# A change to a kernel

A Trainium2 kernel in raw Bass. Each change is traced through the code before it is run; then its result is given, and at the end why.

## The inputs

From the reference program:

~~~python
kernel_name = 'mk_seq_preln_d1_jaxref_r8_dc8236'
_drawn_inputs = setup_inputs
def setup_inputs(seed: int=0):
    np.random.seed(seed)
    _w = jnp.asarray
    def _L0_attn_setup():
        import jax, jax.numpy as jnp
        import numpy as np
        B, S, D = (8, 256, 128)
        key = jax.random.key(seed)
        kx, kw, kb = jax.random.split(key, 3)
        x = jax.random.normal(kx, (B, S, D), dtype=jnp.float32)
        W = jax.random.normal(kw, (3 * D, D), dtype=jnp.float32) * (1.0 / np.sqrt(D))
        b = jax.random.normal(kb, (3 * D,), dtype=jnp.float32) * 0.01
        return {'x': x, 'W': W, 'b': b}
    _L0_attn_in = _L0_attn_setup()
    def _L0_ffn_setup():
        import jax, jax.numpy as jnp
        import numpy as np
        EPS = 1e-08
        def _ternary_linear(x, w):
            alpha = jnp.mean(jnp.abs(w))
            w_t = jnp.sign(w) * (jnp.abs(w) > 0.5 * alpha).astype(w.dtype)
            w_q = w + jax.lax.stop_gradient(w_t - w)
            d = x.shape[-1]
            rms = jnp.sqrt(jnp.sum(x * x, axis=-1, keepdims=True)) / jnp.sqrt(jnp.asarray(d, x.dtype))
            x_norm = x / (rms + EPS)
            return jnp.einsum('bsd,fd->bsf', x_norm, w_q)
        key = jax.random.key(seed)
        k1, k2, k3 = jax.random.split(key, 3)
        d_model, d_ff = (128, 512)
        B, S = (4, 512)
        x = jax.random.normal(k1, (B, S, d_model), dtype=jnp.float32)
        w_up = jax.random.normal(k2, (d_ff, d_model), dtype=jnp.float32) * 0.02
        w_down = jax.random.normal(k3, (d_model, d_ff), dtype=jnp.float32) * 0.02
        return {'x': x, 'w_up': w_up, 'w_down': w_down}
    _L0_ffn_in = _L0_ffn_setup()
    _d = {'L0_attn_x': _L0_attn_in['x'], 'L0_attn_W': _L0_attn_in['W'], 'L0_attn_b': _L0_attn_in['b'], 'L0_ffn_w_up': _L0_ffn_in['w_up'], 'L0_ffn_w_down': _L0_ffn_in['w_down']}
    _x0 = _d['L0_attn_x']
    _d['L0_attn_x'] = jax.random.normal(jax.random.fold_in(jax.random.key(seed), 1), (8, 512, 128), dtype=_x0.dtype)
    del _x0
    return _d
def setup_inputs(seed=0):
    import zlib
    import numpy as np
    out = dict(_drawn_inputs(seed))
    spreads = {}
    factors = {'L0_attn_b': 5.28}
    for name, (base, spread) in spreads.items():
        noise = np.random.default_rng([zlib.crc32(name.encode()), seed]).standard_normal(out[name].shape)
        drawn = base * np.exp(spread * noise) if base else spread * noise
        out[name] = jnp.asarray(drawn.astype(out[name].dtype))
    for name, factor in factors.items():
        out[name] = (out[name] * factor).astype(out[name].dtype)
    return out
~~~

## The kernel

This version passes the check below. Parts that the changes do not touch are left out, as marked.

~~~python
from contextlib import ExitStack
import concourse.bass as bass
from concourse import mybir
P = 128
F32 = mybir.dt.float32
F16 = mybir.dt.float16
ALU = mybir.AluOpType
ACT = mybir.ActivationFunctionType
AX = mybir.AxisListType
LN_EPS = 1e-5
RMS_EPS = 1e-8
S_N = 2.0**12
S_W = 2.0**12
S_M = 2.0**8
S_P = 2.0**12
S_V = 2.0**8
S_H = 2.0**8
LN_S_P = 8.317766166719343
def build(nc, x_d, w_d, bcol_d, bv_d, wup_d, wdn_d, out_d):
    GROUPS, TOKENS, D = x_d.shape
    F = wup_d.shape[1]
    TILES = TOKENS // P
    FC = F // P
    P_SPLIT = TILES - 1
    H_SPLIT = FC - 1
    assert D == P and w_d.shape == (P, 3, D) and FC == 4 and TILES == 4 and GROUPS == 8
    x_v = x_d.rearrange("g (p t) d -> g p (t d)", t=TILES)
    out_v = out_d.rearrange("g (p t) d -> g p (t d)", t=TILES)
    with ExitStack() as ctx:
        def sb(name, shape, dt=F32):
            return ctx.enter_context(nc.sbuf_tensor(name, shape, dt))
        def psum(name, shape, dt=F32):
            return ctx.enter_context(nc.psum_tensor(name, shape, dt))
        def sem(name):
            return ctx.enter_context(nc.semaphore(name))
# ... lines 36 to 54 left out
        m_lo = sb("m_lo", [P, P], F16)
        wv_hi = sb("wv_hi", [P, P], F16)
        wv_lo = sb("wv_lo", [P, P], F16)
        c_hi = sb("c_hi", [P, P], F16)
        c_lo = sb("c_lo", [P, P], F16)
        c_mix = sb("c_mix", [P, P], F16)
        bv_hi = sb("bv_hi", [P, P], F16)
        bv_lo = sb("bv_lo", [P, P], F16)
        bv_mix = sb("bv_mix", [P, P], F16)
        t_gt = sb("t_gt", [P, 2, F], F16)
        t_lt = sb("t_lt", [P, 2, F], F16)
        tern = sb("tern", [P, 2, F], F16)
        tern32 = sb("tern32", [P, D])
        xs = sb("xs", [P, 2, TILES * D])
        bn = sb("bn", [P, 2, TILES, 6])
        mv = sb("mv", [P, 2, TILES, 2])
        nmean = sb("nmean", [P, 2, TILES])
        var2 = sb("var2", [P, 2, 2, TILES])
        root = sb("root", [P, 2, 2, TILES])
        epsroot = sb("epsroot", [P, 2, TILES])
        den = sb("den", [P, 2, TILES])
        rstd = sb("rstd", [P, 2, TILES])
        p_half = sb("p_half", [P, 2, TILES])
        m_half = sb("m_half", [P, TILES])
        xn = sb("xn", [P, 2, TILES * D])
        xT_hi = sb("xT_hi", [P, 2, TOKENS], F16)
        xT_lo = sb("xT_lo", [P, 2, TOKENS], F16)
        kq_hi = sb("kq_hi", [P, TOKENS], F16)
        kq_lo = sb("kq_lo", [P, TOKENS], F16)
        nmax = sb("nmax", [P, TILES])
        nbias = sb("nbias", [P, TILES])
        prob = sb("prob", [P, P_SPLIT, TOKENS])
        prob32 = sb("prob32", [P, 2, TOKENS])
        p_hi = sb("p_hi", [P, 2, P_SPLIT, TOKENS], F16)
        p_lo = sb("p_lo", [P, 2, P_SPLIT, TOKENS], F16)
        psums = sb("psums", [P, TILES])
        rsums = sb("rsums", [P, TILES])
        v_s = sb("v_s", [P, 2, TILES, D])
        v_hi = sb("v_hi", [P, 2, P_SPLIT, D], F16)
# ... lines 94 to 111 left out
        bcol_loaded = sem("bcol_loaded")
        bv_loaded = sem("bv_loaded")
        up_loaded = sem("up_loaded")
        dn_loaded = sem("dn_loaded")
        x_loaded = sem("x_loaded")
        xs_loaded = [sem("xs_loaded_even"), sem("xs_loaded_odd")]
        consts_ready = sem("consts_ready")
        ident_ready = sem("ident_ready")
        prep = sem("prep")
        pe_prep = sem("pe_prep")
        act_prep = sem("act_prep")
        rcp_ready = sem("rcp_ready")
        wsum_ready = sem("wsum_ready")
        wsum_total = sem("wsum_total")
        tern_step = sem("tern_step")
        bn_done = sem("bn_done")
        stats_ready = sem("stats_ready")
        pool_a = sem("pool_a")
        pool_b = sem("pool_b")
        den_ready = sem("den_ready")
        rstd_ready = sem("rstd_ready")
        xn_ready = sem("xn_ready")
        t_done = sem("t_done")
        xhi_ready = sem("xhi_ready")
        xlo_ready = sem("xlo_ready")
        k_done = sem("k_done")
        kqhi_ready = sem("kqhi_ready")
        kqlo_ready = sem("kqlo_ready")
        v_done = sem("v_done")
        scores_done = sem("scores_done")
        max_done = sem("max_done")
        bias_ready = sem("bias_ready")
        exp_done = sem("exp_done")
        phi_ready = sem("phi_ready")
        plo_ready = sem("plo_ready")
        rsum_ready = sem("rsum_ready")
        vs_ready = sem("vs_ready")
        vhi_ready = sem("vhi_ready")
        vlo_ready = sem("vlo_ready")
        pv_done = sem("pv_done")
        x2_ready = sem("x2_ready")
        up_done = sem("up_done")
        gelu_done = sem("gelu_done")
        hhi_act = sem("hhi_act")
        hhi_dve = sem("hhi_dve")
        hlo_ready = sem("hlo_ready")
        sq_ready = sem("sq_ready")
        sqs_ready = sem("sqs_ready")
        q_done = sem("q_done")
        meansq_ready = sem("meansq_ready")
        rms_ready = sem("rms_ready")
        rmsd_ready = sem("rmsd_ready")
        rrms_ready = sem("rrms_ready")
        down_done = sem("down_done")
        x3_ready = sem("x3_ready")
        stored = sem("stored")
        pool_gate = sem("pool_gate")
        dve_gate = sem("dve_gate")
        sp_gate = sem("sp_gate")
        EXP_SCALE, OUT_SCALE, M_SCALE, V_SCALE, T_UP, T_DN, NT_UP, NT_DN = range(8)
        A_END, B_END = GROUPS, 2 * GROUPS
        LOOPS = ((2, 6), (GROUPS + 1, GROUPS + 5))
        def after_first(g, i):
            return g >= 1 or not isinstance(i, int)
        def run_steps(eng, step):
            s = 0
            while s <= B_END:
                loop = [b for a, b in LOOPS if a == s]
                if loop:
                    with eng.Fori(0, loop[0] - s - 1, 2) as i:
                        step(s, i)
                        step(s + 1, i)
                    s = loop[0]
                else:
                    step(s, 0)
                    s += 1
        HI_ON_ACT = (0, 2)
        def h_chunk(s, c):
            return h[:, c, :] if c < H_SPLIT else h32[:, s % 2, :]
        block = ctx.enter_context(nc.Block())
        @block.sync
        def _(sp):
            sp.dma_start(xs[:, 0, :], x_v[0]).then_inc(xs_loaded[0], 16)
            sp.dma_start(w_nat[:, :, :], w_d).then_inc(w_loaded, 16)
            sp.dma_start(xs[:, 1, :], x_v[1]).then_inc(xs_loaded[1], 16)
            sp.wait_ge(dn_loaded, 16)
            sp.wait_ge(xs_loaded[1], 16)
            sp.dma_start(x[:, :, :], x_d.rearrange("g (p t) d -> p g (t d)", t=TILES)).then_inc(x_loaded, 16)
            with sp.Fori(2, GROUPS - 1, 2) as i:
                for u in range(2):
                    sp.wait_ge(xn_ready, i + u - 1)
                    sp.sem_inc(sp_gate, 1)
                    sp.dma_start(xs[:, u, :], x_v[bass.ds(i + u, 1)].rearrange("g p n -> p (g n)")
                                 ).then_inc(xs_loaded[u], 16)
            with sp.Fori(0, GROUPS - 1, 2) as i:
                for u in range(2):
                    sp.wait_ge(xn_ready, i + u + GROUPS - 1)
                    sp.sem_inc(sp_gate, 1)
                    sp.wait_ge(x2_ready, i + u + 1)
                    sp.sem_inc(sp_gate, 1)
                    sp.dma_start(xs[:, u, :], x[:, bass.ds(i + u, 1), :].rearrange("p g n -> p (g n)")
                                 ).then_inc(xs_loaded[u], 16)
# ... lines 214 to 219 left out
        def _(act):
# ... lines 221 to 231 left out
            def value_heads():
                act.wait_ge(bv_loaded, 32)
                nc.scalar.activation(bv_hi[:, :], b_v[:, :], ACT.Identity,
                                     scale=scl[:, V_SCALE:V_SCALE + 1])
                nc.scalar.activation(wv_hi[:, :], w_nat[:, 2, :], ACT.Identity,
                                     scale=scl[:, V_SCALE:V_SCALE + 1]).then_inc(act_prep, 1)
            def x_head(n, i):
                act.wait_ge(t_done, n + 1 + i)
                nc.scalar.copy(xT_hi[:, n % 2, :], psT[:, :]).then_inc(xhi_ready, 1)
            def kq_head(n, i):
                act.wait_ge(k_done, n + 1 + i)
                nc.scalar.mul(kq_hi[:, :], psT[:, :], 1.0 / (S_N * S_M)).then_inc(kqhi_ready, 1)
            def exp(s, i, j):
                act.wait_ge(bias_ready, 2 * (s + i) + j // 2 + 1)
                if s >= 1 and j < P_SPLIT:
                    act.wait_ge(plo_ready, P_SPLIT * (s - 1 + i) + j + 1)
                    if j == 0:
                        act.wait_ge(rsum_ready, s + i)
                out = prob[:, j, :] if j < P_SPLIT else prob32[:, s % 2, :]
                nc.scalar.activation(out, psS[j][:, :], ACT.Exp, bias=nbias[:, j:j + 1],
                                     scale=scl[:, EXP_SCALE:EXP_SCALE + 1],
                                     accum_out=psums[:, j:j + 1]).then_inc(exp_done, 1)
            def p_head(s, i, j):
                act.wait_ge(exp_done, 4 * (s + i) + j + 1)
                nc.scalar.copy(p_hi[:, s % 2, j, :], prob[:, j, :]).then_inc(phi_ready, 1)
            def v_head(s, i):
                act.wait_ge(vs_ready, s + 1 + i)
                nc.scalar.copy(v_hi[:, s % 2, :, :], v_s[:, s % 2, 0:P_SPLIT, :]).then_inc(vhi_ready, 1)
            def gelu(s, i, c):
                g = s - GROUPS
                act.wait_ge(up_done, 4 * (g + i) + c + 1)
                if g >= 1 and c < H_SPLIT:
                    act.wait_ge(hlo_ready, H_SPLIT * (g - 1 + i) + c + 1)
                nc.scalar.activation(h_chunk(s, c), psS[c][:, :], ACT.Gelu, scale=1.0 / S_N).then_inc(gelu_done, 1)
            def h_head_and_square(s, i, c):
                g = s - GROUPS
                act.wait_ge(gelu_done, 4 * (g + i) + c + 1)
                if c in HI_ON_ACT:
                    nc.scalar.mul(h_hi[:, s % 2, c, :], h[:, c, :], S_H).then_inc(hhi_act, 1)
                if g >= 1 and c % 2 == 0:
                    act.wait_ge(sqs_ready, 2 * (g - 1 + i) + c // 2 + 1)
                nc.scalar.square(sq[:, c, :], h_chunk(s, c)).then_inc(sq_ready, 1)
            def step(s, i):
                if s == 0:
                    x_head(0, 0)
                    value_heads()
                    kq_head(0, 0)
                if s + 1 < B_END:
                    x_head(s + 1, i)
                if s < A_END:
                    exp(s, i, 0)
                    exp(s, i, 1)
                    if s + 1 < A_END:
                        kq_head(s + 1, i)
                    p_head(s, i, 0)
                    exp(s, i, 2)
                    p_head(s, i, 1)
                    exp(s, i, 3)
                    p_head(s, i, 2)
                    v_head(s, i)
                elif s < B_END:
                    gelu(s, i, 0)
                    for c in range(1, FC):
                        gelu(s, i, c)
                        h_head_and_square(s, i, c - 1)
                    h_head_and_square(s, i, FC - 1)
            run_steps(act, step)
        @block.gpsimd
        def _(pool):
            nc.gpsimd.memset(b_v[:, :], 0.0).then_inc(consts_ready, 1)
            nc.gpsimd.memset(p_half[:, :, :], 0.5)
            nc.gpsimd.memset(m_half[:, :], -0.5).then_inc(pool_b, 1)
            nc.gpsimd.memset(ident[:, :], 0.0).then_inc(pool_a, 1)
            pool.wait_ge(pool_a, 1)
            nc.gpsimd.affine_select(out=ident[:, :], in_=ident[:, :], compare_op=ALU.not_equal, fill=1.0,
                                    base=0, pattern=[[-1, P]], channel_multiplier=1).then_inc(ident_ready, 1)
            pool.wait_ge(pool_b, 1)
            def normalise(n, i):
                u = n % 2
                attn = n < GROUPS
                pool.wait_ge(stats_ready, n + 1 + i)
                pool.sem_inc(pool_gate, 1)
                mean = mv[:, u, :, 0]
                var = mv[:, u, :, 1]
                nc.gpsimd.tensor_scalar(nmean[:, u, :], mean, -1.0, 1.0, ALU.mult, ALU.mult)
                if attn:
                    nc.gpsimd.tensor_scalar(var2[:, u, 0, :], var, LN_EPS, S_N**-2, ALU.add,
                                            ALU.mult).then_inc(pool_a, 1)
                    pool.wait_ge(pool_a, n + 2 + i)
                    nc.gpsimd.tensor_tensor(rstd[:, u, :], var2[:, u, 0, :], m_half[:, :],
                                            ALU.pow).then_inc(pool_b, 1)
                else:
                    nc.gpsimd.tensor_scalar(var2[:, u, 0, :], var, 1.0, 1.0, ALU.mult, ALU.mult)
                    nc.gpsimd.tensor_scalar(var2[:, u, 1, :], var, LN_EPS, 1.0, ALU.add,
                                            ALU.mult).then_inc(pool_a, 1)
                    pool.wait_ge(pool_a, n + 2 + i)
                    nc.gpsimd.tensor_tensor(root[:, u, :, :], var2[:, u, :, :], p_half[:, :, :],
                                            ALU.pow).then_inc(pool_b, 1)
                    pool.wait_ge(pool_b, n + 2 + i)
                    pool.sem_inc(pool_gate, 1)
                    nc.gpsimd.tensor_scalar(epsroot[:, u, :], root[:, u, 1, :], RMS_EPS / S_N, 1.0,
                                            ALU.mult, ALU.mult)
                    nc.gpsimd.tensor_scalar(den[:, u, :], root[:, u, 0, :], 1.0 / S_N, 1.0,
                                            ALU.mult, ALU.mult).then_inc(den_ready, 1)
                if attn:
                    apply_norm(n, i)
            def apply_norm(n, i):
                u = n % 2
                if n >= 2:
                    pool.wait_ge(t_done, n - 1 + i)
                if n >= GROUPS:
                    pool.wait_ge(rstd_ready, n - GROUPS + 1 + i)
                else:
                    pool.wait_ge(pool_b, n + 2 + i)
                pool.sem_inc(pool_gate, 1)
                for t in range(TILES):
                    last = nc.gpsimd.tensor_scalar(xn[:, u, t * D:(t + 1) * D], xs[:, u, t * D:(t + 1) * D],
                                                   nmean[:, u, t:t + 1], rstd[:, u, t:t + 1], ALU.add, ALU.mult)
                last.then_inc(xn_ready, 1)
            def p_rest(s, i, j):
                pool.wait_ge(phi_ready, P_SPLIT * (s + i) + j + 1)
                nc.gpsimd.tensor_tensor(p_lo[:, s % 2, j, :], prob[:, j, :], p_hi[:, s % 2, j, :],
                                        ALU.subtract).then_inc(plo_ready, 1)
            def add_squares(s, i, k):
                g = s - GROUPS
                pool.wait_ge(sq_ready, 4 * (g + i) + 2 * k + 2)
                if g >= 1 and k == 0:
                    pool.wait_ge(q_done, g + i)
                nc.gpsimd.tensor_tensor(sqs[:, k, :], sq[:, 2 * k, :], sq[:, 2 * k + 1, :],
                                        ALU.add).then_inc(sqs_ready, 1)
            def root_meansq(s, i):
                g = s - GROUPS
                pool.wait_ge(meansq_ready, g + 2 + i)
                nc.gpsimd.tensor_tensor(rms[:, :], meansq[:, :], p_half[:, 0, :], ALU.pow).then_inc(rms_ready, 1)
            def step(s, i):
                if s == 0:
                    normalise(0, 0)
                    normalise(1, 0)
                if s + 2 < B_END:
                    normalise(s + 2, i)
                if s < A_END:
                    p_rest(s, i, 0)
                    p_rest(s, i, 1)
                    if GROUPS <= s + 2:
                        apply_norm(s + 2, i)
                    p_rest(s, i, 2)
                elif s < B_END:
                    if s > A_END:
                        root_meansq(s - 1, i)
                    add_squares(s, i, 0)
                    if s + 2 < B_END:
                        apply_norm(s + 2, i)
                    add_squares(s, i, 1)
                else:
                    root_meansq(s - 1, i)
            run_steps(pool, step)
        @block.vector
        def _(dve):
            def x_at(n, i):
                slot = n % GROUPS
                if isinstance(i, int):
                    return x[:, slot + i, :]
                return x[:, bass.ds(slot + i, 1), :].rearrange("p a n -> p (a n)")
            def token_stats(n, i):
                u = n % 2
                dve.wait_ge(xs_loaded[u], 16 * (n // 2) + 16 + 8 * i)
                for t in range(TILES):
                    last = nc.vector.bn_stats(bn[:, u, t, :], xs[:, u, t * D:(t + 1) * D])
                last.then_inc(bn_done, 1)
            def combine_stats(n, i):
                u = n % 2
                if n >= 2:
                    dve.wait_ge(xn_ready, n - 1 + i)
                dve.wait_ge(bn_done, n + 1 + i)
                dve.sem_inc(dve_gate, 1)
                for t in range(TILES):
                    last = nc.vector.bn_aggr(mv[:, u, t, :], bn[:, u, t, :])
                last.then_inc(stats_ready, 1)
            def stats(n, i):
                token_stats(n, i)
                combine_stats(n, i)
            def x_rest(n, i):
                dve.wait_ge(xhi_ready, n + 1 + i)
                nc.vector.scalar_tensor_tensor(out=xT_lo[:, n % 2, :], in0=psT[:, :], scalar=1.0,
                                               in1=xT_hi[:, n % 2, :], op0=ALU.mult,
                                               op1=ALU.subtract).then_inc(xlo_ready, 1)
            dve.sem_inc(meansq_ready, 1)
            dve.sem_inc(rms_ready, 1)
            dve.sem_inc(x3_ready, 1)
            nc.vector.memset(part[:, :], 0.0)
            nc.vector.memset(bk_sel[:, :], 0.0)
            nc.vector.memset(ones[:, :], 1.0)
            nc.vector.memset(c_mix[:, :], 0.0)
            nc.vector.memset(bv_mix[:, :], 0.0).then_inc(prep, 1)
            nc.vector.memset(big[:, :], S_N)
            dve.wait_ge(prep, 1)
            dve.wait_ge(bcol_loaded, 16)
            nc.vector.tensor_scalar(b_abs[:, :], b_col[:, :], -1.0, None, ALU.mult)
            nc.vector.tensor_copy(bk_sel[:, 0:1], b_col[:, 1:2])
            nc.vector.tensor_copy(bk_sel[:, 64:65], b_col[:, 1:2]).then_inc(prep, 1)
            dve.wait_ge(prep, 2)
            nc.vector.tensor_tensor(b_abs[:, :], b_abs[:, :], b_col[:, :], ALU.max)
            token_stats(0, 0)
            dve.wait_ge(w_loaded, 16)
            nc.vector.tensor_reduce(part[:, 0:3], w_nat[:, :, :], AX.X, ALU.max,
                                    apply_absolute_value=True).then_inc(prep, 1)
            combine_stats(0, 0)
            dve.wait_ge(prep, 3)
            nc.vector.tensor_tensor(part[:, 0:3], part[:, 0:3], b_abs[:, :], ALU.max).then_inc(prep, 1)
            token_stats(1, 0)
            dve.wait_ge(pe_prep, 1)
            nc.vector.reduce_max(mcol[:, :], psW[:, 0:P], AX.X).then_inc(prep, 1)
            combine_stats(1, 0)
            dve.wait_ge(prep, 5)
            nc.vector.tensor_scalar(diag[:, 0:3], ident[:, 0:3], mcol[:, 0:1], None, ALU.mult).then_inc(prep, 1)
            dve.wait_ge(pe_prep, 2)
            nc.vector.tensor_scalar(tot[:, 0:3], psW[:, P:P + 3], 1e-30, None, ALU.max).then_inc(prep, 1)
            dve.wait_ge(prep, 7)
            nc.vector.reciprocal(rcp[:, 0:3], tot[:, 0:3]).then_inc(rcp_ready, 1)
            nc.vector.tensor_scalar(scl[:, EXP_SCALE:EXP_SCALE + 1], tot[:, 0:1], tot[:, 1:2],
                                    1.0 / (D * S_N), ALU.mult, ALU.mult)
            nc.vector.tensor_scalar(scl[:, OUT_SCALE:OUT_SCALE + 1], tot[:, 2:3], 1.0 / (S_P * S_V), None,
                                    ALU.mult)
            dve.wait_ge(rcp_ready, 1)
            nc.vector.tensor_scalar(scl[:, M_SCALE:M_SCALE + 1], rcp[:, 0:1], rcp[:, 1:2], S_M, ALU.mult, ALU.mult)
            nc.vector.tensor_scalar(scl[:, V_SCALE:V_SCALE + 1], rcp[:, 2:3], S_W, None,
                                    ALU.mult).then_inc(prep, 1)
            dve.wait_ge(prep, 8)
            dve.wait_ge(act_prep, 1)
            nc.vector.scalar_tensor_tensor(out=m_lo[:, :], in0=psS[0][:, 0:P], scalar=scl[:, M_SCALE:M_SCALE + 1],
                                           in1=m_hi[:, :], op0=ALU.mult, op1=ALU.subtract)
            nc.vector.scalar_tensor_tensor(out=c_mix[64:65, :], in0=psS[0][64:65, P:2 * P],
                                           scalar=scl[64:65, M_SCALE:M_SCALE + 1],
                                           in1=c_hi[64:65, :], op0=ALU.mult, op1=ALU.subtract)
            nc.vector.tensor_copy(c_mix[0:1, :], c_hi[0:1, :]).then_inc(prep, 1)
            x_rest(0, 0)
            token_stats(2, 0)
            dve.wait_ge(act_prep, 2)
            nc.vector.scalar_tensor_tensor(out=bv_mix[64:65, :], in0=b_v[64:65, :],
                                           scalar=scl[64:65, V_SCALE:V_SCALE + 1],
                                           in1=bv_hi[64:65, :], op0=ALU.mult, op1=ALU.subtract)
            nc.vector.tensor_copy(bv_mix[0:1, :], bv_hi[0:1, :])
            nc.vector.scalar_tensor_tensor(out=wv_lo[:, :], in0=w_nat[:, 2, :],
                                           scalar=scl[:, V_SCALE:V_SCALE + 1],
                                           in1=wv_hi[:, :], op0=ALU.mult, op1=ALU.subtract).then_inc(prep, 1)
            def weight_sums():
                dve.wait_ge(up_loaded, 16)
                nc.vector.tensor_reduce(wsum[:, 0:1], ffn_w[:, 0, :], AX.X, ALU.add, apply_absolute_value=True)
                dve.wait_ge(dn_loaded, 16)
                nc.vector.tensor_reduce(wsum[:, 1:2], ffn_w[:, 1, :], AX.X,
                                        ALU.add, apply_absolute_value=True).then_inc(wsum_ready, 1)
            def ternary_weights():
                dve.wait_ge(wsum_total, 1)
                nc.vector.tensor_scalar(scl[:, T_UP:T_DN + 1], psQ[:, 0:2], 0.5 / (F * D), None, ALU.mult)
                nc.vector.tensor_scalar(scl[:, NT_UP:NT_DN + 1], psQ[:, 0:2], -0.5 / (F * D), None,
                                        ALU.mult).then_inc(tern_step, 1)
                dve.wait_ge(tern_step, 1)
                for k in range(2):
                    src = ffn_w[:, k, :]
                    nc.vector.tensor_scalar(t_gt[:, k, :], src, scl[:, T_UP + k:T_UP + k + 1], None, ALU.is_gt)
                    last = nc.vector.tensor_scalar(t_lt[:, k, :], src, scl[:, NT_UP + k:NT_UP + k + 1], None,
                                                   ALU.is_lt)
                last.then_inc(tern_step, 1)
# ... lines 495 to 497 left out
                dve.wait_ge(tern_step, 3)
                nc.vector.tensor_scalar(tern32[:, :], tern[:, 1, H_SPLIT * D:FC * D], S_H, None,
                                        ALU.mult).then_inc(tern_step, 1)
            def kq_rest(n, i):
                dve.wait_ge(kqhi_ready, n + 1 + i)
                nc.vector.scalar_tensor_tensor(out=kq_lo[:, :], in0=psT[:, :], scalar=1.0 / (S_N * S_M),
                                               in1=kq_hi[:, :], op0=ALU.mult,
                                               op1=ALU.subtract).then_inc(kqlo_ready, 1)
            def maximum(s, i, j):
                n = 4 * (s + i) + j + 1
                dve.wait_ge(scores_done, n)
                nc.vector.tensor_reduce(nmax[:, j:j + 1], psS[j][:, :], AX.X, ALU.max,
                                        negate=True).then_inc(max_done, 1)
            def exp_bias(s, i, k):
                dve.wait_ge(max_done, 4 * (s + i) + 2 * k + 2)
                nc.vector.tensor_scalar(nbias[:, 2 * k:2 * k + 2], nmax[:, 2 * k:2 * k + 2], scl[:, EXP_SCALE:EXP_SCALE + 1],
                                        LN_S_P, ALU.mult, ALU.add).then_inc(bias_ready, 1)
            def divide_values(s, i):
                dve.wait_ge(exp_done, 4 * (s + i) + 4)
                nc.vector.reciprocal(rsums[:, :], psums[:, :]).then_inc(rsum_ready, 1)
                dve.wait_ge(rsum_ready, s + 1 + i)
                dve.wait_ge(v_done, s + 1 + i)
                nc.vector.scalar_tensor_tensor(
                    out=v_s[:, s % 2, :, :], in0=psV[:, :, :], scalar=S_V * S_P / (S_N * S_W),
                    in1=rsums[:, :].unsqueeze(2).to_broadcast([P, TILES, D]),
                    op0=ALU.mult, op1=ALU.mult).then_inc(vs_ready, 1)
            def v_rest(s, i):
                dve.wait_ge(vhi_ready, s + 1 + i)
                nc.vector.tensor_tensor(v_lo[:, s % 2, :, :], v_s[:, s % 2, 0:P_SPLIT, :], v_hi[:, s % 2, :, :],
                                        ALU.subtract).then_inc(vlo_ready, 1)
            def add_attention(s, i):
                if s == 0:
                    dve.wait_ge(x_loaded, 16)
                dve.wait_ge(pv_done, s + 1 + i)
                xg = x_at(s, i)
                nc.vector.scalar_tensor_tensor(out=xg, in0=psO[:, :, :].rearrange("p t d -> p (t d)"),
                                               scalar=scl[:, OUT_SCALE:OUT_SCALE + 1], in1=xg,
                                               op0=ALU.mult, op1=ALU.add).then_inc(x2_ready, 1)
            def norm_reciprocal(n, i):
                u = n % 2
                dve.wait_ge(den_ready, n - GROUPS + 1 + i)
                nc.vector.tensor_tensor(den[:, u, :], den[:, u, :], epsroot[:, u, :], ALU.add).then_inc(rmsd_ready, 1)
                dve.wait_ge(rmsd_ready, n - GROUPS + 1 + i)
                nc.vector.reciprocal(rstd[:, u, :], den[:, u, :]).then_inc(rstd_ready, 1)
            def h_head(s, i, c):
                g = s - GROUPS
                dve.wait_ge(gelu_done, 4 * (g + i) + c + 1)
                nc.vector.tensor_scalar(h_hi[:, s % 2, c, :], h[:, c, :], S_H, None, ALU.mult).then_inc(hhi_dve, 1)
            def h_rest(s, i, c):
                g = s - GROUPS
                if c in HI_ON_ACT:
                    dve.wait_ge(hhi_act, len(HI_ON_ACT) * (g + i) + HI_ON_ACT.index(c) + 1)
                else:
                    dve.wait_ge(hhi_dve, (H_SPLIT - len(HI_ON_ACT)) * (g + i) + c // 2 + 1)
                nc.vector.scalar_tensor_tensor(out=h_lo[:, s % 2, c, :], in0=h[:, c, :], scalar=S_H,
                                               in1=h_hi[:, s % 2, c, :], op0=ALU.mult,
                                               op1=ALU.subtract).then_inc(hlo_ready, 1)
            def mean_square(s, i):
                g = s - GROUPS
                dve.wait_ge(q_done, g + 1 + i)
                if after_first(g, i):
                    dve.wait_ge(rms_ready, g + i + 1)
                nc.vector.tensor_scalar(meansq[:, :], psQ[:, 0:TILES], 1.0 / F, None, ALU.mult).then_inc(meansq_ready, 1)
            def rms_reciprocal(s, i):
                g = s - GROUPS
                dve.wait_ge(rms_ready, g + 2 + i)
                nc.vector.tensor_scalar(rmsd[:, :], rms[:, :], RMS_EPS, S_H, ALU.add, ALU.mult).then_inc(rrms_ready, 1)
                dve.wait_ge(rrms_ready, 2 * (g + i) + 1)
                nc.vector.reciprocal(rrms[:, :], rmsd[:, :]).then_inc(rrms_ready, 1)
            def add_ffn(s, i):
                g = s - GROUPS
                dve.wait_ge(rrms_ready, 2 * (g + i) + 2)
                dve.wait_ge(down_done, g + 1 + i)
                xg = x_at(s, i)
                for t in range(TILES):
                    last = nc.vector.scalar_tensor_tensor(
                        out=xg[:, t * D:(t + 1) * D], in0=psO[:, t, :], scalar=rrms[:, t:t + 1],
                        in1=xg[:, t * D:(t + 1) * D], op0=ALU.mult, op1=ALU.add)
                last.then_inc(x3_ready, 1)
            def step(s, i):
                if s == 0:
                    kq_rest(0, 0)
                    combine_stats(2, 0)
                if s + 1 < B_END:
                    x_rest(s + 1, i)
                if s < A_END:
                    maximum(s, i, 0)
                    maximum(s, i, 1)
                    exp_bias(s, i, 0)
                    maximum(s, i, 2)
                    maximum(s, i, 3)
                    exp_bias(s, i, 1)
                    if s + 2 >= GROUPS:
                        norm_reciprocal(s + 2, i)
                    token_stats(s + 3, i)
                    if s + 1 < A_END:
                        kq_rest(s + 1, i)
                    divide_values(s, i)
                    combine_stats(s + 3, i)
                    v_rest(s, i)
                    if s >= 1:
                        add_attention(s - 1, i)
                    if s == 0:
                        weight_sums()
                    if s == 1:
                        ternary_weights()
                elif s < B_END:
                    if s == A_END:
                        add_attention(A_END - 1, 0)
                    if s + 3 < B_END:
                        token_stats(s + 3, i)
                    h_rest(s, i, 0)
                    if s + 3 < B_END:
                        combine_stats(s + 3, i)
                    if s > A_END:
                        mean_square(s - 1, i)
                    if s + 2 < B_END:
                        norm_reciprocal(s + 2, i)
                    h_head(s, i, 1)
                    h_rest(s, i, 1)
                    if s > A_END:
                        rms_reciprocal(s - 1, i)
                    h_rest(s, i, 2)
                    if s > A_END:
                        add_ffn(s - 1, i)
                else:
                    mean_square(s - 1, i)
                    rms_reciprocal(s - 1, i)
                    add_ffn(s - 1, i)
            run_steps(dve, step)
        @block.tensor
        def _(pe):
            pe.wait_ge(prep, 4)
            pe.wait_ge(ident_ready, 1)
            nc.tensor.transpose(psW[:, 0:P], part[:, :], ident[:, :]).then_inc(pe_prep, 1)
            nc.tensor.matmul(psS[0][:, 0:P], w_nat[:, 1, :], w_nat[:, 0, :], start=True, stop=True)
            nc.tensor.matmul(psS[0][:, P:2 * P], bk_sel[:, :], w_nat[:, 0, :], start=True, stop=True)
            pe.wait_ge(prep, 6)
            nc.tensor.matmul(psW[:, P:P + 3], ones[:, :], diag[:, 0:3], start=True, stop=True).then_inc(pe_prep, 1)
            def transposes(n, i):
                pe.wait_ge(xn_ready, n + 1 + i)
                if n >= 1:
                    pe.wait_ge(xlo_ready, n + i)
                    if n <= GROUPS:
                        pe.wait_ge(kqlo_ready, n + i)
                for t in range(TILES):
                    last = nc.tensor.transpose(psT[:, t * P:(t + 1) * P], xn[:, n % 2, t * D:(t + 1) * D],
                                               ident[:, :])
                last.then_inc(t_done, 1)
            def project_keys(n, i):
                pe.wait_ge(xlo_ready, n + 1 + i)
                nc.tensor.matmul(psT[:, :], m_hi[:, :], xT_hi[:, n % 2, :], start=True, stop=False)
                nc.tensor.matmul(psT[:, :], m_hi[:, :], xT_lo[:, n % 2, :], start=False, stop=False)
                nc.tensor.matmul(psT[:, :], m_lo[:, :], xT_hi[:, n % 2, :], start=False, stop=False)
                nc.tensor.matmul(psT[:, :], c_mix[:, :], big[:, :], start=False, stop=True).then_inc(k_done, 1)
            def project_values(n, i):
                if n >= 1:
                    pe.wait_ge(vs_ready, n + i)
                for t in range(TILES):
                    hi = xT_hi[:, n % 2, t * P:(t + 1) * P]
                    lo = xT_lo[:, n % 2, t * P:(t + 1) * P]
                    nc.tensor.matmul(psV[:, t, :], hi, wv_hi[:, :], start=True, stop=False)
                    nc.tensor.matmul(psV[:, t, :], hi, wv_lo[:, :], start=False, stop=False)
                    nc.tensor.matmul(psV[:, t, :], lo, wv_hi[:, :], start=False, stop=False)
                    last = nc.tensor.matmul(psV[:, t, :], big[:, 0:P], bv_mix[:, :], start=False, stop=True)
                last.then_inc(v_done, 1)
            def scores(s, i):
                pe.wait_ge(kqlo_ready, s + 1 + i)
                for j in range(TILES):
                    if s >= 1:
                        pe.wait_ge(exp_done, 4 * (s - 1 + i) + j + 1)
                    hi = kq_hi[:, j * P:(j + 1) * P]
                    lo = kq_lo[:, j * P:(j + 1) * P]
                    nc.tensor.matmul(psS[j][:, :], hi, xT_hi[:, s % 2, :], start=True, stop=False)
                    nc.tensor.matmul(psS[j][:, :], hi, xT_lo[:, s % 2, :], start=False, stop=False)
                    nc.tensor.matmul(psS[j][:, :], lo, xT_hi[:, s % 2, :], start=False,
                                     stop=True).then_inc(scores_done, 1)
# ... lines 675 to 691 left out
            def project_up(s, i):
                g = s - GROUPS
                pe.wait_ge(xlo_ready, s + 1 + i)
                for c in range(FC):
                    if g >= 1:
                        pe.wait_ge(gelu_done, 4 * (g - 1 + i) + c + 1)
                    else:
                        pe.wait_ge(exp_done, 4 * (A_END - 1) + c + 1)
                    w = tern[:, 0, c * P:(c + 1) * P]
                    nc.tensor.matmul(psS[c][:, :], w, xT_hi[:, s % 2, :], start=True, stop=False)
                    nc.tensor.matmul(psS[c][:, :], w, xT_lo[:, s % 2, :], start=False,
                                     stop=True).then_inc(up_done, 1)
            def sum_squares(s, i):
                g = s - GROUPS
                pe.wait_ge(sqs_ready, 2 * (g + i) + 2)
                if after_first(g, i):
                    pe.wait_ge(meansq_ready, g + i + 1)
                for t in range(TILES):
                    nc.tensor.matmul(psQ[:, t:t + 1], sqs[:, 0, t * P:(t + 1) * P], ones[:, 0:1],
                                     start=True, stop=False)
                    last = nc.tensor.matmul(psQ[:, t:t + 1], sqs[:, 1, t * P:(t + 1) * P], ones[:, 0:1],
                                            start=False, stop=True)
                last.then_inc(q_done, 1)
# ... lines 715 to 732 left out
            def step(s, i):
                if s == 0:
                    transposes(0, 0)
                    pe.wait_ge(prep, 9)
                    project_keys(0, 0)
                if s + 1 < B_END:
                    transposes(s + 1, i)
                if s < A_END:
                    scores(s, i)
                    if s == 0:
                        pe.wait_ge(prep, 10)
                    project_values(s, i)
                    if s + 1 < A_END:
                        project_keys(s + 1, i)
                    if s >= 1:
                        weigh_values(s - 1, i)
                    if s == 0:
                        pe.wait_ge(wsum_ready, 1)
                        nc.tensor.matmul(psQ[:, 0:2], ones[:, :], wsum[:, :], start=True,
                                         stop=True).then_inc(wsum_total, 1)
                else:
                    if s == A_END:
                        weigh_values(A_END - 1, 0)
                        pe.wait_ge(tern_step, 4)
                    if s < B_END:
                        project_up(s, i)
                    if s > A_END:
                        sum_squares(s - 1, i)
                        project_down(s - 1, i)
            run_steps(pe, step)
def kernel(L0_attn_x, L0_attn_W, L0_attn_b, L0_ffn_w_up, L0_ffn_w_down):
# ... lines 764 to 780 left out
    args = [nc.dram_tensor(f"in_{name}", a.shape, mybir.dt.from_np(a.dtype), kind="ExternalInput").ap()
            for name, a in arrays.items()]
    out = nc.dram_tensor("out", x.shape, F32, kind="ExternalOutput").ap()
# ... lines 784 to 787 left out
~~~

## The check

Each version is built for the chip and then run in the instruction-level simulator with its race detector on. The run must end, and the outputs must be finite and agree with the reference within bounds. A version can fail by a data race, a semaphore race, a deadlock, NaN or inf, wrong values, a read of memory that it has not written, or a refusal by the build. The simulator fills memory that was never written with NaN and refuses most reads of bytes that still belong to an earlier tile.

## Change 1, to the kernel above

~~~diff
--- before.py
+++ after.py
@@ -71,7 +71,6 @@
         nmean = sb("nmean", [P, 2, TILES])
         var2 = sb("var2", [P, 2, 2, TILES])
         root = sb("root", [P, 2, 2, TILES])
-        epsroot = sb("epsroot", [P, 2, TILES])
         den = sb("den", [P, 2, TILES])
         rstd = sb("rstd", [P, 2, TILES])
         p_half = sb("p_half", [P, 2, TILES])
@@ -128,6 +127,8 @@
         stats_ready = sem("stats_ready")
         pool_a = sem("pool_a")
         pool_b = sem("pool_b")
+        norm_stats = sem("norm_stats")
+        root_ready = sem("root_ready")
         den_ready = sem("den_ready")
         rstd_ready = sem("rstd_ready")
         xn_ready = sem("xn_ready")
@@ -160,7 +161,6 @@
         q_done = sem("q_done")
         meansq_ready = sem("meansq_ready")
         rms_ready = sem("rms_ready")
-        rmsd_ready = sem("rmsd_ready")
         rrms_ready = sem("rrms_ready")
         down_done = sem("down_done")
         x3_ready = sem("x3_ready")
@@ -185,6 +185,7 @@
                 else:
                     step(s, 0)
                     s += 1
+        FFN_POOL = "nr01"
         HI_ON_ACT = (0, 2)
         def h_chunk(s, c):
             return h[:, c, :] if c < H_SPLIT else h32[:, s % 2, :]
@@ -306,35 +307,15 @@
             nc.gpsimd.affine_select(out=ident[:, :], in_=ident[:, :], compare_op=ALU.not_equal, fill=1.0,
                                     base=0, pattern=[[-1, P]], channel_multiplier=1).then_inc(ident_ready, 1)
             pool.wait_ge(pool_b, 1)
-            def normalise(n, i):
+            def roots(n, i):
                 u = n % 2
-                attn = n < GROUPS
-                pool.wait_ge(stats_ready, n + 1 + i)
-                pool.sem_inc(pool_gate, 1)
-                mean = mv[:, u, :, 0]
-                var = mv[:, u, :, 1]
-                nc.gpsimd.tensor_scalar(nmean[:, u, :], mean, -1.0, 1.0, ALU.mult, ALU.mult)
-                if attn:
-                    nc.gpsimd.tensor_scalar(var2[:, u, 0, :], var, LN_EPS, S_N**-2, ALU.add,
-                                            ALU.mult).then_inc(pool_a, 1)
-                    pool.wait_ge(pool_a, n + 2 + i)
-                    nc.gpsimd.tensor_tensor(rstd[:, u, :], var2[:, u, 0, :], m_half[:, :],
+                pool.wait_ge(norm_stats, n + 1 + i)
+                if n < GROUPS:
+                    nc.gpsimd.tensor_tensor(rstd[:, u, :], var2[:, u, 1, :], m_half[:, :],
                                             ALU.pow).then_inc(pool_b, 1)
                 else:
-                    nc.gpsimd.tensor_scalar(var2[:, u, 0, :], var, 1.0, 1.0, ALU.mult, ALU.mult)
-                    nc.gpsimd.tensor_scalar(var2[:, u, 1, :], var, LN_EPS, 1.0, ALU.add,
-                                            ALU.mult).then_inc(pool_a, 1)
-                    pool.wait_ge(pool_a, n + 2 + i)
                     nc.gpsimd.tensor_tensor(root[:, u, :, :], var2[:, u, :, :], p_half[:, :, :],
-                                            ALU.pow).then_inc(pool_b, 1)
-                    pool.wait_ge(pool_b, n + 2 + i)
-                    pool.sem_inc(pool_gate, 1)
-                    nc.gpsimd.tensor_scalar(epsroot[:, u, :], root[:, u, 1, :], RMS_EPS / S_N, 1.0,
-                                            ALU.mult, ALU.mult)
-                    nc.gpsimd.tensor_scalar(den[:, u, :], root[:, u, 0, :], 1.0 / S_N, 1.0,
-                                            ALU.mult, ALU.mult).then_inc(den_ready, 1)
-                if attn:
-                    apply_norm(n, i)
+                                            ALU.pow).then_inc(root_ready, 1)
             def apply_norm(n, i):
                 u = n % 2
                 if n >= 2:
@@ -365,23 +346,27 @@
                 nc.gpsimd.tensor_tensor(rms[:, :], meansq[:, :], p_half[:, 0, :], ALU.pow).then_inc(rms_ready, 1)
             def step(s, i):
                 if s == 0:
-                    normalise(0, 0)
-                    normalise(1, 0)
+                    for n in range(2):
+                        roots(n, 0)
+                        apply_norm(n, 0)
                 if s + 2 < B_END:
-                    normalise(s + 2, i)
+                    roots(s + 2, i)
+                if s + 2 < A_END:
+                    apply_norm(s + 2, i)
                 if s < A_END:
                     p_rest(s, i, 0)
+                    if s + 2 >= A_END:
+                        apply_norm(s + 2, i)
                     p_rest(s, i, 1)
-                    if GROUPS <= s + 2:
-                        apply_norm(s + 2, i)
                     p_rest(s, i, 2)
                 elif s < B_END:
-                    if s > A_END:
-                        root_meansq(s - 1, i)
-                    add_squares(s, i, 0)
-                    if s + 2 < B_END:
-                        apply_norm(s + 2, i)
-                    add_squares(s, i, 1)
+                    for what in FFN_POOL:
+                        if what == "r" and s > A_END:
+                            root_meansq(s - 1, i)
+                        if what == "n" and s + 2 < B_END:
+                            apply_norm(s + 2, i)
+                        if what in "01":
+                            add_squares(s, i, int(what))
                 else:
                     root_meansq(s - 1, i)
             run_steps(pool, step)
@@ -407,9 +392,14 @@
                 for t in range(TILES):
                     last = nc.vector.bn_aggr(mv[:, u, t, :], bn[:, u, t, :])
                 last.then_inc(stats_ready, 1)
-            def stats(n, i):
-                token_stats(n, i)
-                combine_stats(n, i)
+            def norm_inputs(n, i):
+                u = n % 2
+                dve.wait_ge(stats_ready, n + 1 + i)
+                var = mv[:, u, :, 1]
+                nc.vector.tensor_scalar(nmean[:, u, :], mv[:, u, :, 0], -1.0, None, ALU.mult)
+                nc.vector.tensor_scalar(var2[:, u, 0, :], var, S_N**-2, None, ALU.mult)
+                nc.vector.tensor_scalar(var2[:, u, 1, :], var, LN_EPS, S_N**-2, ALU.add,
+                                        ALU.mult).then_inc(norm_stats, 1)
             def x_rest(n, i):
                 dve.wait_ge(xhi_ready, n + 1 + i)
                 nc.vector.scalar_tensor_tensor(out=xT_lo[:, n % 2, :], in0=psT[:, :], scalar=1.0,
@@ -439,11 +429,13 @@
             dve.wait_ge(prep, 3)
             nc.vector.tensor_tensor(part[:, 0:3], part[:, 0:3], b_abs[:, :], ALU.max).then_inc(prep, 1)
             token_stats(1, 0)
+            norm_inputs(0, 0)
             dve.wait_ge(pe_prep, 1)
             nc.vector.reduce_max(mcol[:, :], psW[:, 0:P], AX.X).then_inc(prep, 1)
             combine_stats(1, 0)
             dve.wait_ge(prep, 5)
             nc.vector.tensor_scalar(diag[:, 0:3], ident[:, 0:3], mcol[:, 0:1], None, ALU.mult).then_inc(prep, 1)
+            norm_inputs(1, 0)
             dve.wait_ge(pe_prep, 2)
             nc.vector.tensor_scalar(tot[:, 0:3], psW[:, P:P + 3], 1e-30, None, ALU.max).then_inc(prep, 1)
             dve.wait_ge(prep, 7)
@@ -465,7 +457,6 @@
                                            in1=c_hi[64:65, :], op0=ALU.mult, op1=ALU.subtract)
             nc.vector.tensor_copy(c_mix[0:1, :], c_hi[0:1, :]).then_inc(prep, 1)
             x_rest(0, 0)
-            token_stats(2, 0)
             dve.wait_ge(act_prep, 2)
             nc.vector.scalar_tensor_tensor(out=bv_mix[64:65, :], in0=b_v[64:65, :],
                                            scalar=scl[64:65, V_SCALE:V_SCALE + 1],
@@ -535,9 +526,11 @@
                                                op0=ALU.mult, op1=ALU.add).then_inc(x2_ready, 1)
             def norm_reciprocal(n, i):
                 u = n % 2
+                dve.wait_ge(root_ready, n - GROUPS + 1 + i)
+                nc.vector.scalar_tensor_tensor(out=den[:, u, :], in0=root[:, u, 1, :], scalar=RMS_EPS,
+                                               in1=root[:, u, 0, :], op0=ALU.mult,
+                                               op1=ALU.add).then_inc(den_ready, 1)
                 dve.wait_ge(den_ready, n - GROUPS + 1 + i)
-                nc.vector.tensor_tensor(den[:, u, :], den[:, u, :], epsroot[:, u, :], ALU.add).then_inc(rmsd_ready, 1)
-                dve.wait_ge(rmsd_ready, n - GROUPS + 1 + i)
                 nc.vector.reciprocal(rstd[:, u, :], den[:, u, :]).then_inc(rstd_ready, 1)
             def h_head(s, i, c):
                 g = s - GROUPS
@@ -577,7 +570,9 @@
             def step(s, i):
                 if s == 0:
                     kq_rest(0, 0)
+                    token_stats(2, 0)
                     combine_stats(2, 0)
+                    norm_inputs(2, 0)
                 if s + 1 < B_END:
                     x_rest(s + 1, i)
                 if s < A_END:
@@ -595,6 +590,7 @@
                     divide_values(s, i)
                     combine_stats(s + 3, i)
                     v_rest(s, i)
+                    norm_inputs(s + 3, i)
                     if s >= 1:
                         add_attention(s - 1, i)
                     if s == 0:
@@ -615,6 +611,8 @@
                         norm_reciprocal(s + 2, i)
                     h_head(s, i, 1)
                     h_rest(s, i, 1)
+                    if s + 3 < B_END:
+                        norm_inputs(s + 3, i)
                     if s > A_END:
                         rms_reciprocal(s - 1, i)
                     h_rest(s, i, 2)
~~~

### Trace

1. Hunks in order.
 - SBUF: `epsroot` is removed.
 - Semaphores: `norm_stats` and `root_ready` are added, `rmsd_ready` removed.
 - `FFN_POOL = "nr01"` is added.
 - Pool: `normalise` becomes `roots` (reads `var2`, writes `rstd` or `root`). The `nmean`, `var2`, `epsroot` and `den` writes leave Pool.
 - Pool `step`: `apply_norm` moves. It follows `roots` for n<8, follows `p_rest(s,i,0)` for s=6,7, and in FFN steps comes before `root_meansq`.
 - DVE: unused `stats` is removed. `norm_inputs` is new (reads `mv`, writes `nmean`, `var2`, increments `norm_stats`).
 - DVE prologue: `norm_inputs(0)` and `norm_inputs(1)` are inserted, and `token_stats(2)` moves into step 0.
 - `norm_reciprocal` now builds `den` from `root`.
 - DVE `step`: `norm_inputs(2)` at s=0, `norm_inputs(s+3)` after `v_rest` and, in FFN, after `h_rest(s,i,1)`.

2. Names and space. `epsroot` was written in `normalise` and read in `norm_reciprocal`, and both uses are gone. `rmsd_ready` was used only in `norm_reciprocal`; `rms_reciprocal` uses `rrms_ready`. SBUF shrinks and there is one more semaphore net. The printed code leaves no stale name.

3. Values. Attention: `var2[:,u,1] = (var+LN_EPS)*S_N**-2`, and pow -0.5 gives S_N/sqrt(var+eps). The old code put the same number in row 0, and `roots` now reads row 1. FFN: row 0 is var*S_N**-2 and row 1 is (var+eps)*S_N**-2. The square roots are sqrt(var)/S_N and sqrt(var+eps)/S_N, so den = root1*RMS_EPS + root0. The old sum was root0/S_N + root1*RMS_EPS/S_N, which is equal. Is the S_N factor applied twice? No: the removed `1.0 / S_N` on `den` was its former place.

4. Legality. `norm_inputs` uses `tensor_scalar` on SBUF F32 [P,4] views, with `None` as the second scalar as elsewhere on DVE. `scalar_tensor_tensor` on `root` takes two SBUF inputs, both starting at partition 0, so no different-quadrant start arises. Pool touches no PSUM.

5. Read after write in `norm_inputs(n)`. `last.then_inc(stats_ready, 1)` is on the fourth `bn_aggr`, and `dve.wait_ge(stats_ready, n + 1 + i)` precedes the reads. The Trainium skill warns that a same-engine read-after-write needs a semaphore; this wait supplies it. The three outputs `nmean`, `var2` row 0 and `var2` row 1 are disjoint, and the third instruction carries the increment. Pool's `wait_ge(norm_stats, n+1+i)` in `roots(n)` precedes both its `var2` read and the later `nmean` read in `apply_norm(n)`. DVE is a strict FIFO, so the last increment covers the first two.

6. Can DVE overwrite `nmean` slot 0 for n=2 while Pool still applies n=0? `combine_stats(2)` runs `dve.wait_ge(xn_ready, 1)` first, and `norm_inputs(2)` comes after it. `xn_ready`=1 is `apply_norm(0)` complete. Middle: n=8 needs `xn_ready` 7, which is `apply_norm(6)`. Last: n=15 needs 14, which is `apply_norm(13)`.
 `var2` has one more reader, `roots(n-2)`. For attention, `apply_norm(n-2)` waited `pool_b`, which counts that instruction. For FFN it waited `rstd_ready`, behind `den_ready`, behind `root_ready`. Both precede that `xn_ready`, so the overwrite is ordered.

7. `pool_b` count. The memsets give 1, then `roots(0)` gives 2 and `roots(7)` gives 9. The wait in `apply_norm(n)` is n+2: 2 for n=0, 9 for n=7. FFN no longer increments it and no FFN wait uses it. `pool_a` reaches 1 and is waited at 1.

8. `rstd`, `root` and `den` reuse. `roots(n)` writes `rstd` (n<8) after `norm_stats` n+1, which lies behind `xn_ready` n-1, so the read by `apply_norm(n-2)` is finished on all Pool cores. DVE's first `rstd` write, n=8, follows `root_ready` 1, issued after the same chain. `root` of n=8 is read by DVE before `rstd_ready` 1; `roots(10)` follows `norm_stats` 11, behind `xn_ready` 9, behind that. `den` goes through `wait_ge(den_ready, n-7+i)` before `reciprocal`: 1 for n=8, 8 for n=15. `root_ready` has the same counts. Each new semaphore has a single incrementing engine.

9. `mv` and `bn`. `norm_inputs(n)` reads `mv` slot u, and `combine_stats(n+2)` rewrites it after `xn_ready` n+1, which needed `norm_stats` n+1. `token_stats(n+2)` writes `bn` after a load the SP issued only behind `xn_ready` n+1. Both slots are free by then.

10. Loops. First loop: s=2,3 with i=0,2 gives steps 2 to 5. `norm_inputs(5)` at i=0 waits `stats_ready` 6, at i=2 waits 8. `norm_inputs(6)` at i=2 really handles n=8, and it has no branch on n. Pool's static n=4,5 becomes at most 7, so the attention branch is right. Second loop, steps 9 to 12: DVE reaches 15 (13 at i=2), Pool reaches 14. Step 13 is printed straight: `roots(15)`, no `norm_inputs(16)`. `"n" in "01"` is false, so `int(what)` sees only 0 and 1.

11. Prologue progress. Does DVE wait on Pool for something Pool cannot give? `norm_inputs(0)` needs its own `stats_ready` 1. Pool then does `roots(0)`, `apply_norm(0)`, and the same for 1 after `norm_inputs(1)`, which is issued before the `pe_prep` 2 wait. `apply_norm(0)` and `apply_norm(1)` have no `t_done` wait. PE transposes group 0, ACT heads it, DVE reaches `prep` 9 and 10, then `kq_rest(0)`. `token_stats(2)` needs the SP load behind `xn_ready` 1, already given. Pool's `roots(2)` waits `norm_stats` 3 after that. PE's `transposes(1)` needs `xn_ready` 2, `xlo_ready` 1 and `kqlo_ready` 1, none behind Pool's wait.

12. Attention progress, s=4. Pool `roots(6)` waits `norm_stats` 7, produced in DVE step 3 after `v_rest(3)`. That needs `v_head(3)`, hence `exp(3,·)`, whose Pool needs are `plo_ready` of step 2. Pool finished those two steps back. Step 3's `exp_bias` and `maximum` need `scores(3)`, needing `xT` of 3, from `apply_norm(3)` in Pool step 1. No cycle.

13. Transition. s=6: Pool does `roots(8)` (DVE step 5), `p_rest(6,0)`, then `apply_norm(8)` on `rstd_ready` 1. DVE step 6 gives it in `norm_reciprocal(8)`, which needs only `root_ready` 1. `combine_stats(9)` needs `xn_ready` 8, Pool step 5. s=7: `norm_reciprocal(9)` needs `roots(9)`, needing DVE step 6; `combine_stats(10)` needs `xn_ready` 9, Pool step 6. `t_done` 8 for `apply_norm(9)` is `transposes(7)`, PE step 6. The order stays acyclic.

14. FFN progress, s=10, order "nr01". `roots(12)` needs `norm_inputs(12)` in DVE step 9 after `h_rest(9,1)`. ACT's squares there need `sqs_ready` of step 8, given. `apply_norm(12)` needs `rstd_ready` 5: DVE step 10 first does `h_rest(10,0)`, `combine_stats(13)` (`xn_ready` 12, Pool step 9) and `mean_square(9)`.
 Can that last one wait for the delayed `root_meansq(9)`? It waits `q_done` 2 and `rms_ready` 2. The initial `sem_inc` plus `root_meansq(8)` in Pool step 9 make 2. `q_done` 2 needs `sqs_ready` 4, Pool step 9, and `meansq_ready` 2, DVE step 9. So no.
 `rms_reciprocal(9)` then waits `root_meansq(9)`, behind `apply_norm(12)`, whose `rstd_ready` DVE has already issued. `rms` is overwritten only after `mean_square(9)`, which follows the earlier `rms_reciprocal(8)` on DVE.

15. Tail. s=14: no `n` item, `root_meansq(13)` then both sums. s=16: only `root_meansq(15)`, behind `mean_square(15)`. `project_down` and `weigh_values` are left out; their printed calls and the buffers touched here do not meet.

16. Removed waits. The old Pool `stats_ready` wait is replaced by `norm_stats`, which is later. The removed `pool_gate` increments sat before instructions that are gone or preceded by a single-instruction wait in `roots`; nothing printed waits on that semaphore.

17. Weighing: no fault was followed to a failure. The riskiest new access is DVE's write of `nmean` and `var2` into a slot Pool reads, closed by `dve.wait_ge(xn_ready, n - 1 + i)` in `combine_stats`. The next risk is the FFN order with `n` ahead of `r`, closed by `norm_reciprocal` preceding `rms_reciprocal` on DVE. The forecast is a pass.

Verdict before the run: it passes the check (chance of passing: 90 in 100).

### Result

The version passed the check.

## Why change 1 passed

A near version read memory that it had not written, or went out of bounds:

~~~text
RuntimeError: Attempt to read data for sbuf tensor var2 (id: 42) accessed memory that's partially uninitialized
~~~

From that version to this one:

~~~diff
--- before.py
+++ after.py
@@ -312,5 +312,5 @@
                 pool.wait_ge(norm_stats, n + 1 + i)
                 if n < GROUPS:
-                    nc.gpsimd.tensor_tensor(rstd[:, u, :], var2[:, u, 0, :], m_half[:, :],
+                    nc.gpsimd.tensor_tensor(rstd[:, u, :], var2[:, u, 1, :], m_half[:, :],
                                             ALU.pow).then_inc(pool_b, 1)
                 else:
@@ -398,10 +398,7 @@
                 var = mv[:, u, :, 1]
                 nc.vector.tensor_scalar(nmean[:, u, :], mv[:, u, :, 0], -1.0, None, ALU.mult)
-                if n >= GROUPS:
-                    nc.vector.tensor_scalar(var2[:, u, 1, :], var, LN_EPS, S_N**-2, ALU.add, ALU.mult)
-                    nc.vector.tensor_scalar(var2[:, u, 0, :], var, S_N**-2, None, ALU.mult).then_inc(norm_stats, 1)
-                else:
-                    nc.vector.tensor_scalar(var2[:, u, 0, :], var, LN_EPS, S_N**-2, ALU.add,
-                                            ALU.mult).then_inc(norm_stats, 1)
+                nc.vector.tensor_scalar(var2[:, u, 0, :], var, S_N**-2, None, ALU.mult)
+                nc.vector.tensor_scalar(var2[:, u, 1, :], var, LN_EPS, S_N**-2, ALU.add,
+                                        ALU.mult).then_inc(norm_stats, 1)
             def x_rest(n, i):
                 dve.wait_ge(xhi_ready, n + 1 + i)
~~~

The rule comes from the code. `run_steps` traces a loop body once, so a Python test on `n` sees the traced number and not `n + i`. `LOOPS` gives steps 2 to 5 the bodies s=2 and s=3 with `i` = 0 and 2. DVE prepares the inputs three groups ahead, so the traced numbers are 5 and 6, and 6 with `i`=2 is really group 8, the first FFN group.

The near version tested `if n >= GROUPS:` in `norm_inputs`. For that trip the test is 6 >= 8, false, so only `var2[:, u, 0, :]` was written. No earlier even group had written row 1 of slot 0 either. Pool handles group 8 in the straight step 6, where `roots(8)` takes the FFN branch and reads `var2[:, u, :, :]`, both rows. The message names `var2` and says it is partially uninitialized. It names no instruction, so `roots(8)` is likely rather than shown, but every other FFN group, 9 to 15, is traced with n >= 8 and fills both rows.

The passing version writes both rows for every group, with no branch. Attention reads `var2[:, u, 1, :]`, the row with LN_EPS. The branch left in `roots` is safe because Pool looks only two ahead: traced 4 and 5 reach 7 at most.

On a chip. No chip run of this version is shown, and a pass in the simulator leaves that open.

The trace in hindsight. The forecast was right. Step 10 decided it: "`norm_inputs(6)` at i=2 really handles n=8, and it has no branch on n", with Pool's traced 4 and 5 reaching only 7. Step 17 ranked the slot reuse behind `xn_ready` as the riskiest access and did not name this place. Step 3 had already shown that row 1 carries the attention value. The result settles, for the simulator, the slot reuse of steps 6 to 9 and the order of "nr01" in step 14. Step 15 touches the left-out `project_down` and `weigh_values`, and rests only on their printed calls.

To carry over. When work moves to an engine that runs further ahead inside a rolled loop, recompute the largest real group that each traced body covers, and check every Python branch on the group number against it, together with what the consumer reads.
